# A change to a kernel

A Trainium2 kernel in raw Bass. Each change is traced through the code before it is run; then its result is given, and at the end why.

## The inputs

The reference program's inputs, by name, type and shape:

~~~text
dense_ctx: float32 [2048, 16]
ids: int32 [2048, 27]
tbl_0: float32 [1250, 128]
tbl_1: float32 [1000, 128]
tbl_2: float32 [1250, 128]
tbl_3: float32 [1250, 128]
tbl_4: float32 [1250, 128]
tbl_5: float32 [1250, 128]
tbl_6: float32 [125000, 128]
tbl_7: float32 [12500, 128]
tbl_8: float32 [1000, 128]
tbl_9: float32 [1250, 128]
tbl_10: float32 [12500, 128]
tbl_11: float32 [1250, 128]
tbl_12: float32 [1000, 128]
tbl_13: float32 [1250, 128]
tbl_14: float32 [12500, 128]
tbl_15: float32 [12500, 128]
tbl_16: float32 [12500, 128]
tbl_17: float32 [1000, 128]
tbl_18: float32 [1000, 128]
tbl_19: float32 [1250, 128]
tbl_20: float32 [1000, 128]
tbl_21: float32 [1250, 128]
tbl_22: float32 [1000, 128]
tbl_23: float32 [1250, 128]
tbl_24: float32 [1000, 128]
tbl_25: float32 [1250, 128]
tbl_26: float32 [1250, 128]
W_top1: float32 [367, 512]
b_top1: float32 [512]
W_top2: float32 [512, 256]
b_top2: float32 [256]
W_top3: float32 [256, 1]
~~~

## The kernel

This version passes the check below.

~~~python
from contextlib import ExitStack
import numpy as np
import concourse.bass as bass
from concourse import mybir
P = 128
FEATURES = 27
DIM = 128
BATCH = 2048
CTX = 16
HID1, HID2 = 512, 256
TILES = BATCH // P
GROUP = 4
GROUPS = TILES // GROUP
WIDE = GROUP * P
QUAD = 32
QUADS = P // QUAD
SLOT = 7
TURNS = (FEATURES + 3) // 4
UNIT_SETS = 8
UNIT = UNIT_SETS * QUADS
UNITS = P // UNIT
TURNS_PER_BANK = GROUP * TURNS // 2
WEIGHT_LOADS = 5
def turn_slots(k):
    return min(4, FEATURES - 4 * k)
def tower(nc, ids, tables, ctx_rows, w1, b1, w2, b2, w3, out):
    fp32 = mybir.dt.float32
    ACT = mybir.ActivationFunctionType
    ALU = mybir.AluOpType
    with ExitStack() as stack:
        def sb(name, shape, dt=fp32):
            return stack.enter_context(nc.sbuf_tensor(name, shape, dt))
        def sem(name):
            return stack.enter_context(nc.semaphore(name))
        ids_sb = sb("ids_sb", [P, TILES * FEATURES], mybir.dt.int32)
        ids_now = sb("ids_now", [P, GROUP * FEATURES], mybir.dt.int32)
        rows = sb("rows", [P, GROUP, FEATURES, DIM])
        emb = sb("emb", [P, 2, P, QUAD])
        inter = sb("inter", [P, SLOT, WIDE])
        hid1 = sb("hid1", [P, HID1 // P, WIDE])
        hid2 = sb("hid2", [P, HID2 // P, WIDE])
        w1_sb = sb("w1_sb", [P, SLOT, HID1])
        w2_sb = sb("w2_sb", [P, HID1 // P, HID2])
        w3_sb = sb("w3_sb", [P, HID2 // P])
        b1_sb = sb("b1_sb", [P, HID1 // P])
        b2_sb = sb("b2_sb", [P, HID2 // P])
        ctx_sb = sb("ctx_sb", [P, TILES, CTX])
        ctx_t = sb("ctx_t", [P, BATCH])
        ident = sb("ident", [P, P])
        y_sb = sb("y_sb", [P, TILES])
        ps_t = [stack.enter_context(nc.psum_tensor(f"ps_t{i}", [P, 4, P], fp32)) for i in range(2)]
        ps_g = [stack.enter_context(nc.psum_tensor(f"ps_g{i}", [P, UNIT_SETS, P], fp32)) for i in range(2)]
        ps_h = [stack.enter_context(nc.psum_tensor(f"ps_h{i}", [P, WIDE], fp32)) for i in range(2)]
        ids_in = sem("ids_in")
        ids_staged = sem("ids_staged")
        pool_passed = sem("pool_passed")
        ctx_in = sem("ctx_in")
        weights_in = sem("weights_in")
        ident_zero = sem("ident_zero")
        ident_ready = sem("ident_ready")
        rows_in = [[sem(f"rows_in_{s}_{k}") for k in range(TURNS)] for s in range(GROUP)]
        turn_done = [sem(f"turn_done_{i}") for i in range(2)]
        turn_out = [sem(f"turn_out_{i}") for i in range(2)]
        pads_zero = sem("pads_zero")
        unit_done = [sem(f"unit_done_{i}") for i in range(2)]
        unit_out_dve = sem("unit_out_dve")
        unit_out_act = sem("unit_out_act")
        ctx_turned = sem("ctx_turned")
        ctx_t_ready = sem("ctx_t_ready")
        ctx_placed = sem("ctx_placed")
        layer1_done = sem("layer1_done")
        layer1_out = sem("layer1_out")
        layer2_done = sem("layer2_done")
        layer2_out = sem("layer2_out")
        layer3_done = sem("layer3_done")
        layer3_out = sem("layer3_out")
        out_stored = sem("out_stored")
        block = stack.enter_context(nc.Block())
        @block.sync
        def _(sp):
            sp.dma_start(ids_sb[:, :], ids).then_inc(ids_in, 16)
            sp.dma_start(ctx_sb[:, :, :], ctx_rows).then_inc(ctx_in, 16)
            sp.dma_start(w1_sb[:, :, :], w1).then_inc(weights_in, 16)
            sp.dma_start(w2_sb[:, :, :], w2).then_inc(weights_in, 16)
            sp.dma_start(b1_sb[:, :], b1).then_inc(weights_in, 16)
            sp.dma_start(b2_sb[:, :], b2).then_inc(weights_in, 16)
            sp.dma_start(w3_sb[:, :], w3).then_inc(weights_in, 16)
            sp.wait_ge(layer3_out, GROUPS + 1)
            sp.dma_start(out, y_sb[:, :]).then_inc(out_stored, 16)
            sp.wait_ge(out_stored, 16)
        @block.gpsimd
        def _(pool):
            nc.gpsimd.memset(ident[:, :], 0.0).then_inc(ident_zero, 1)
            pool.wait_ge(ident_zero, 1)
            nc.gpsimd.affine_select(out=ident[:, :], in_=ident[:, :], compare_op=ALU.not_equal, fill=1.0,
                                    base=0, pattern=[[-1, P]], channel_multiplier=1).then_inc(ident_ready, 1)
            pool.wait_ge(ids_in, 16)
            def gather_group(indices, g):
                for s in range(GROUP):
                    if g is not None:
                        last = (s + 1) * TURNS - 1
                        pool.wait_ge(turn_done[last % 2], (g - 1) * TURNS_PER_BANK + (last // 2 + 1))
                        pool.sem_inc(pool_passed, 1)
                    for f in range(FEATURES):
                        at = s * FEATURES + f
                        nc.gpsimd.indirect_dma_start(
                            rows[:, s, f, :], None, tables[f],
                            bass.IndirectOffsetOnAxis(ap=indices[:, at:at + 1], axis=0),
                        ).then_inc(rows_in[s][f // 4], 16)
            gather_group(ids_sb, None)
            with pool.Fori(1, GROUPS) as g:
                last = GROUP * TURNS - 1
                pool.wait_ge(turn_done[last % 2], g * TURNS_PER_BANK)
                pool.sem_inc(pool_passed, 1)
                nc.gpsimd.tensor_copy(ids_now[:, :], ids_sb[:, bass.ds(g * (GROUP * FEATURES), GROUP * FEATURES)]
                                      ).then_inc(ids_staged, 1)
                pool.wait_ge(ids_staged, g)
                pool.sem_inc(pool_passed, 1)
                gather_group(ids_now, g)
        @block.tensor
        def _(pe):
            pe.wait_ge(ident_ready, 1)
            pe.wait_ge(ctx_in, 16)
            for t in range(TILES):
                last = nc.tensor.transpose(ps_g[t // UNIT_SETS][0:CTX, t % UNIT_SETS, :], ctx_sb[:, t, :], ident[:, :])
            last.then_inc(ctx_turned, 1)
            pe.wait_ge(ctx_t_ready, 2)
            pe.wait_ge(pads_zero, 2)
            pe.wait_ge(weights_in, 16 * WEIGHT_LOADS)
            with pe.Fori(0, GROUPS) as g:
                for s in range(GROUP):
                    for k in range(TURNS):
                        turn = s * TURNS + k
                        pe.wait_ge(rows_in[s][k], (g + 1) * (16 * turn_slots(k)))
                        pe.wait_ge(turn_out[turn % 2], g * TURNS_PER_BANK + (turn // 2 + 1))
                        for i in range(turn_slots(k)):
                            last = nc.tensor.transpose(ps_t[turn % 2][:, i, :], rows[:, s, 4 * k + i, :], ident[:, :])
                        last.then_inc(turn_done[turn % 2], 1)
                    for i in range(2):
                        pe.wait_ge(turn_out[i], g * TURNS_PER_BANK + (((s + 1) * TURNS + 1 - i) // 2 + 1))
                    for u in range(UNITS):
                        unit = s * UNITS + u
                        pe.wait_ge(unit_out_dve, g * (GROUP * UNITS) + (unit + 1))
                        pe.wait_ge(unit_out_act, g * (GROUP * UNITS) + (unit + 1))
                        for c in range(UNIT_SETS):
                            b = u * UNIT + c * QUADS
                            last = nc.tensor.matmul(
                                ps_g[unit % 2][:, c, 0:QUADS * FEATURES].rearrange("p (b f) -> p b f", b=QUADS),
                                emb[:, s % 2, b:b + QUADS, :].rearrange("p b f -> p (b f)"),
                                emb[:, s % 2, b:b + QUADS, 0:FEATURES], start=True, stop=True)
                        last.then_inc(unit_done[unit % 2], 1)
                pe.wait_ge(unit_out_dve, (g + 1) * (GROUP * UNITS) + 2)
                pe.wait_ge(unit_out_act, (g + 1) * (GROUP * UNITS) + 2)
                pe.wait_ge(ctx_placed, g + 1)
                for c in range(HID1 // P):
                    if c < 2:
                        pe.wait_ge(layer3_out, g + 1)
                    else:
                        pe.wait_ge(layer1_out, g * (HID1 // P) + (c - 1))
                    for j in range(SLOT):
                        last = nc.tensor.matmul(ps_h[c % 2][:, :], w1_sb[:, j, c * P:(c + 1) * P], inter[:, j, :],
                                                start=(j == 0), stop=(j == SLOT - 1))
                    last.then_inc(layer1_done, 1)
                pe.wait_ge(layer1_out, (g + 1) * (HID1 // P))
                for c in range(HID2 // P):
                    for j in range(HID1 // P):
                        last = nc.tensor.matmul(ps_h[c % 2][:, :], w2_sb[:, j, c * P:(c + 1) * P], hid1[:, j, :],
                                                start=(j == 0), stop=(j == HID1 // P - 1))
                    last.then_inc(layer2_done, 1)
                pe.wait_ge(layer2_out, (g + 1) * (HID2 // P))
                for s in range(GROUP):
                    for j in range(HID2 // P):
                        last = nc.tensor.matmul(ps_h[0][:, s:s + 1], hid2[:, j, s * P:(s + 1) * P], w3_sb[:, j:j + 1],
                                                start=(j == 0), stop=(j == HID2 // P - 1))
                last.then_inc(layer3_done, 1)
        def copy_turn(engine, copy, s, k, g):
            turn, n = s * TURNS + k, turn_slots(k)
            engine.wait_ge(turn_done[turn % 2], g * TURNS_PER_BANK + (turn // 2 + 1))
            copy(emb[:, s % 2, :, 4 * k:4 * k + n], ps_t[turn % 2][:, 0:n, :].rearrange("p f b -> p b f")
                 ).then_inc(turn_out[turn % 2], 1)
        def copy_blocks(copy, unit, which, done):
            for j in which:
                for q in range(QUADS):
                    n = min(SLOT, FEATURES - q * SLOT)
                    to = inter[QUAD * q:QUAD * (q + 1), 0:n, unit * UNIT:(unit + 1) * UNIT]
                    last = copy(to.rearrange("p m (c b) -> p b c m", b=QUADS)[:, j],
                                ps_g[unit % 2][QUAD * j:QUAD * (j + 1), :,
                                               j * FEATURES + q * SLOT:j * FEATURES + q * SLOT + n])
            last.then_inc(done, 1)
        @block.vector
        def _(dve):
            dve.sem_inc(turn_out[0], 1)
            dve.sem_inc(unit_out_dve, 2)
            dve.sem_inc(layer3_out, 1)
            nc.vector.memset(emb[:, :, :, FEATURES:QUAD], 0.0).then_inc(pads_zero, 1)
            nc.vector.memset(inter[P - QUAD:P, SLOT - 1, :], 0.0).then_inc(pads_zero, 1)
            dve.wait_ge(ctx_turned, 1)
            nc.vector.tensor_copy(ctx_t[P - QUAD:P - QUAD + CTX, 0:BATCH // 2],
                                  ps_g[0][0:CTX, :, :].rearrange("p t b -> p (t b)")).then_inc(ctx_t_ready, 1)
            with dve.Fori(0, GROUPS) as g:
                for s in range(GROUP):
                    for k in range(TURNS):
                        if (s * TURNS + k) % 2 == 0:
                            copy_turn(dve, nc.vector.tensor_copy, s, k, g)
                    for unit in range(s * UNITS, (s + 1) * UNITS):
                        dve.wait_ge(unit_done[unit % 2], g * (GROUP * UNITS // 2) + (unit // 2 + 1))
                        copy_blocks(nc.vector.tensor_copy, unit, (0, 1), unit_out_dve)
                dve.wait_ge(layer3_done, g + 1)
                nc.vector.tensor_copy(y_sb[:, bass.ds(g * GROUP, GROUP)], ps_h[0][:, 0:GROUP]).then_inc(layer3_out, 1)
        @block.scalar
        def _(act):
            act.sem_inc(turn_out[1], 1)
            act.sem_inc(unit_out_act, 2)
            act.wait_ge(ctx_turned, 1)
            nc.scalar.copy(ctx_t[P - QUAD:P - QUAD + CTX, BATCH // 2:BATCH],
                           ps_g[1][0:CTX, :, :].rearrange("p t b -> p (t b)")).then_inc(ctx_t_ready, 1)
            act.wait_ge(ctx_t_ready, 2)
            act.wait_ge(pads_zero, 2)
            act.wait_ge(weights_in, 16 * WEIGHT_LOADS)
            with act.Fori(0, GROUPS) as g:
                for s in range(GROUP):
                    for k in range(TURNS):
                        if (s * TURNS + k) % 2 == 1:
                            copy_turn(act, nc.scalar.copy, s, k, g)
                    if s == 0:
                        nc.scalar.copy(inter[P - QUAD:P - QUAD + CTX, SLOT - 1, :],
                                       ctx_t[P - QUAD:P - QUAD + CTX, bass.ds(g * WIDE, WIDE)]).then_inc(ctx_placed, 1)
                    for unit in range(s * UNITS, (s + 1) * UNITS):
                        act.wait_ge(unit_done[unit % 2], g * (GROUP * UNITS // 2) + (unit // 2 + 1))
                        copy_blocks(nc.scalar.copy, unit, (2, 3), unit_out_act)
                for c in range(HID1 // P):
                    act.wait_ge(layer1_done, g * (HID1 // P) + (c + 1))
                    nc.scalar.activation(hid1[:, c, :], ps_h[c % 2][:, :], ACT.Relu, bias=b1_sb[:, c:c + 1]
                                         ).then_inc(layer1_out, 1)
                for c in range(HID2 // P):
                    act.wait_ge(layer2_done, g * (HID2 // P) + (c + 1))
                    nc.scalar.activation(hid2[:, c, :], ps_h[c % 2][:, :], ACT.Relu, bias=b2_sb[:, c:c + 1]
                                         ).then_inc(layer2_out, 1)
def spread_rows(w_top1):
    spread = np.zeros((P, SLOT, HID1), w_top1.dtype)
    first, second = np.triu_indices(FEATURES, k=1)
    spread[QUAD * (second // SLOT) + first, second % SLOT] = w_top1[:len(first)]
    spread[P - QUAD:P - QUAD + CTX, SLOT - 1] = w_top1[len(first):]
    return spread
def kernel(**inputs):
    import concourse.bacc as bacc
    from concourse.bass_utils import run_bass_kernel_spmd
    nc = bacc.Bacc("TRN2", target_bir_lowering=False, num_devices=1)
    arrays = {}
    def dram(name, a):
        arrays[name] = a = np.ascontiguousarray(a)
        return nc.dram_tensor(name, a.shape, mybir.dt.from_np(a.dtype), kind="ExternalInput").ap()
    x = {name: np.asarray(a) for name, a in inputs.items()}
    out = nc.dram_tensor("y", (BATCH, 1), mybir.dt.float32, kind="ExternalOutput").ap()
    tower(
        nc,
        dram("ids", x["ids"].reshape(P, TILES * FEATURES)),
        [dram(f"tbl_{f}", x[f"tbl_{f}"]) for f in range(FEATURES)],
        dram("dense_ctx", x["dense_ctx"].reshape(P, TILES, CTX)),
        dram("w1", spread_rows(x["W_top1"])),
        dram("b1", x["b_top1"].reshape(HID1 // P, P).T),
        dram("w2", x["W_top2"].reshape(HID1 // P, P, HID2).transpose(1, 0, 2)),
        dram("b2", x["b_top2"].reshape(HID2 // P, P).T),
        dram("w3", x["W_top3"].reshape(HID2 // P, P).T),
        out.rearrange("(p t) o -> p (t o)", p=P),
    )
    results = run_bass_kernel_spmd(nc, [arrays], core_ids=[0]).results[0]
    return results["y"]
~~~

## The check

Each version is built for the chip and then run in the instruction-level simulator with its race detector on. The run must end, and the outputs must be finite and agree with the reference within bounds. A version can fail by a data race, a semaphore race, a deadlock, NaN or inf, wrong values, a read of memory that it has not written, or a refusal by the build. The simulator fills memory that was never written with NaN and refuses most reads of bytes that still belong to an earlier tile.

## Change 1, to the kernel above

~~~diff
--- before.py
+++ after.py
@@ -9,22 +9,32 @@
 CTX = 16
 HID1, HID2 = 512, 256
 TILES = BATCH // P
-GROUP = 4
+GROUP = 2
 GROUPS = TILES // GROUP
 WIDE = GROUP * P
 QUAD = 32
 QUADS = P // QUAD
 SLOT = 7
-TURNS = (FEATURES + 3) // 4
 UNIT_SETS = 8
 UNIT = UNIT_SETS * QUADS
-UNITS = P // UNIT
-TURNS_PER_BANK = GROUP * TURNS // 2
-WEIGHT_LOADS = 5
+UNITS = WIDE // UNIT
+SMALL_ROWS = 1000
+CHUNKS = 8
+ROWS_P = SMALL_ROWS // CHUNKS
+SMALL = 8
+LARGE = FEATURES - SMALL
+TURNS = (LARGE + 3) // 4
+GROUP_TURNS = SMALL // 2 + GROUP * TURNS
+PER_BANK = GROUP_TURNS // 2
+CTX_AT = P - QUAD
 def turn_slots(k):
-    return min(4, FEATURES - 4 * k)
-def tower(nc, ids, tables, ctx_rows, w1, b1, w2, b2, w3, out):
-    fp32 = mybir.dt.float32
+    return min(4, LARGE - 4 * k)
+def small_turn(k):
+    return k // 2 if k < SMALL // 2 else k // 2 + TURNS
+def tile_turn(s, k):
+    return SMALL // 4 + k if s == 0 else SMALL // 2 + TURNS + k
+def tower(nc, ids, ids_small, large_tables, small_tables, ctx_t, w1_upper, w1_lower, b1, w2, b2, w3, out):
+    fp32, fp32r, int32 = mybir.dt.float32, mybir.dt.float32r, mybir.dt.int32
     ACT = mybir.ActivationFunctionType
     ALU = mybir.AluOpType
     with ExitStack() as stack:
@@ -32,42 +42,61 @@
             return stack.enter_context(nc.sbuf_tensor(name, shape, dt))
         def sem(name):
             return stack.enter_context(nc.semaphore(name))
-        ids_sb = sb("ids_sb", [P, TILES * FEATURES], mybir.dt.int32)
-        ids_now = sb("ids_now", [P, GROUP * FEATURES], mybir.dt.int32)
-        rows = sb("rows", [P, GROUP, FEATURES, DIM])
-        emb = sb("emb", [P, 2, P, QUAD])
-        inter = sb("inter", [P, SLOT, WIDE])
+        ids_sb = sb("ids_sb", [P, TILES * LARGE], int32)
+        ids_now = sb("ids_now", [P, GROUP, LARGE], int32)
+        rows = sb("rows", [P, GROUP, LARGE, DIM])
+        side = sb("side", [P, BATCH])
+        ids_row = sb("ids_row", [SMALL, WIDE], fp32r)
+        picks = sb("picks", [SMALL, SMALL, P], fp32r)
+        row_no = sb("row_no", [P, CHUNKS])
+        raw = sb("raw", [P, 2, CHUNKS * DIM])
+        low_h = sb("low_h", [P, HID1], fp32r)
+        low_raw = sb("low_raw", [P, HID1])
+        row_int = sb("row_int", [P, CHUNKS], int32)
+        table_h = sb("table_h", [P, SMALL, CHUNKS, DIM], fp32r)
+        table_l = sb("table_l", [P, SMALL, CHUNKS, DIM], fp32r)
+        onehot = sb("onehot", [P, 2, CHUNKS, WIDE], fp32r)
+        emb = sb("emb", [P, WIDE, QUAD])
+        inter_h = sb("inter_h", [P, SLOT, WIDE], fp32r)
+        inter_l = sb("inter_l", [P, SLOT, WIDE], fp32r)
         hid1 = sb("hid1", [P, HID1 // P, WIDE])
         hid2 = sb("hid2", [P, HID2 // P, WIDE])
-        w1_sb = sb("w1_sb", [P, SLOT, HID1])
+        w1_sb = sb("w1_sb", [P, SLOT, HID1], fp32r)
         w2_sb = sb("w2_sb", [P, HID1 // P, HID2])
         w3_sb = sb("w3_sb", [P, HID2 // P])
         b1_sb = sb("b1_sb", [P, HID1 // P])
         b2_sb = sb("b2_sb", [P, HID2 // P])
-        ctx_sb = sb("ctx_sb", [P, TILES, CTX])
-        ctx_t = sb("ctx_t", [P, BATCH])
         ident = sb("ident", [P, P])
         y_sb = sb("y_sb", [P, TILES])
-        ps_t = [stack.enter_context(nc.psum_tensor(f"ps_t{i}", [P, 4, P], fp32)) for i in range(2)]
+        ps_t = [stack.enter_context(nc.psum_tensor(f"ps_t{i}", [P, 4 * P], fp32)) for i in range(2)]
         ps_g = [stack.enter_context(nc.psum_tensor(f"ps_g{i}", [P, UNIT_SETS, P], fp32)) for i in range(2)]
-        ps_h = [stack.enter_context(nc.psum_tensor(f"ps_h{i}", [P, WIDE], fp32)) for i in range(2)]
+        ps_h = stack.enter_context(nc.psum_tensor("ps_h", [P, 2, WIDE], fp32))
+        ps_i = stack.enter_context(nc.psum_tensor("ps_i", [P, 2, WIDE], fp32))
         ids_in = sem("ids_in")
         ids_staged = sem("ids_staged")
         pool_passed = sem("pool_passed")
+        ids_small_in = sem("ids_small_in")
         ctx_in = sem("ctx_in")
         weights_in = sem("weights_in")
-        ident_zero = sem("ident_zero")
-        ident_ready = sem("ident_ready")
+        raw_in = [sem(f"raw_in_{i}") for i in range(2)]
+        raw_high = sem("raw_high")
+        raw_used = sem("raw_used")
+        const_zero = sem("const_zero")
+        const_made = sem("const_made")
+        pads_zero = sem("pads_zero")
+        picks_made = sem("picks_made")
+        row_no_made = sem("row_no_made")
+        low_made = sem("low_made")
+        ids_row_ready = sem("ids_row_ready")
+        ids_spread = [sem(f"ids_spread_{i}") for i in range(2)]
+        onehot_ready = [sem(f"onehot_ready_{i}") for i in range(2)]
+        onehot_used = [sem(f"onehot_used_{i}") for i in range(2)]
         rows_in = [[sem(f"rows_in_{s}_{k}") for k in range(TURNS)] for s in range(GROUP)]
-        turn_done = [sem(f"turn_done_{i}") for i in range(2)]
+        transposed = sem("transposed")
         turn_out = [sem(f"turn_out_{i}") for i in range(2)]
-        pads_zero = sem("pads_zero")
-        unit_done = [sem(f"unit_done_{i}") for i in range(2)]
-        unit_out_dve = sem("unit_out_dve")
-        unit_out_act = sem("unit_out_act")
-        ctx_turned = sem("ctx_turned")
-        ctx_t_ready = sem("ctx_t_ready")
-        ctx_placed = sem("ctx_placed")
+        unit_done = sem("unit_done")
+        unit_high = sem("unit_high")
+        unit_low = sem("unit_low")
         layer1_done = sem("layer1_done")
         layer1_out = sem("layer1_out")
         layer2_done = sem("layer2_done")
@@ -75,12 +104,32 @@
         layer3_done = sem("layer3_done")
         layer3_out = sem("layer3_out")
         out_stored = sem("out_stored")
+        def block_aps(u, j, q, inter):
+            n = min(SLOT, FEATURES - q * SLOT)
+            to = inter[QUAD * q:QUAD * (q + 1), 0:n, u * UNIT:(u + 1) * UNIT]
+            of = ps_g[u % 2][QUAD * j:QUAD * (j + 1), :, j * FEATURES + q * SLOT:j * FEATURES + q * SLOT + n]
+            return to.rearrange("p m (c b) -> p b c m", b=QUADS)[:, j], of
+        def raw_arrived(n):
+            return sum(16 if m < SMALL else 32 for m in range(n % 2, n + 1, 2))
         block = stack.enter_context(nc.Block())
         @block.sync
         def _(sp):
             sp.dma_start(ids_sb[:, :], ids).then_inc(ids_in, 16)
-            sp.dma_start(ctx_sb[:, :, :], ctx_rows).then_inc(ctx_in, 16)
-            sp.dma_start(w1_sb[:, :, :], w1).then_inc(weights_in, 16)
+            sp.dma_start(side[0:SMALL, :].bitcast(int32), ids_small).then_inc(ids_small_in, 16)
+            for n in range(SMALL + SLOT):
+                if n >= 2:
+                    sp.wait_ge(raw_used, n - 1)
+                if n < SMALL:
+                    sp.dma_start(raw[0:ROWS_P, n % 2, :], small_tables[n].rearrange("(p c) d -> p (c d)", c=CHUNKS)
+                                 ).then_inc(raw_in[n % 2], 16)
+                else:
+                    j = n - SMALL
+                    sp.dma_start(raw[:, n % 2, 0:HID1], w1_upper[:, j, :]).then_inc(raw_in[n % 2], 16)
+                    sp.dma_start(raw[:, n % 2, HID1:2 * HID1], w1_lower[:, j, :]).then_inc(raw_in[n % 2], 16)
+                if n == 0:
+                    for copy in range(2):
+                        sp.dma_start(side[CTX_AT + copy * CTX:CTX_AT + (copy + 1) * CTX, :], ctx_t
+                                     ).then_inc(ctx_in, 16)
             sp.dma_start(w2_sb[:, :, :], w2).then_inc(weights_in, 16)
             sp.dma_start(b1_sb[:, :], b1).then_inc(weights_in, 16)
             sp.dma_start(b2_sb[:, :], b2).then_inc(weights_in, 16)
@@ -90,158 +139,294 @@
             sp.wait_ge(out_stored, 16)
         @block.gpsimd
         def _(pool):
-            nc.gpsimd.memset(ident[:, :], 0.0).then_inc(ident_zero, 1)
-            pool.wait_ge(ident_zero, 1)
+            def gather_tile(indices, s):
+                for i in range(LARGE):
+                    nc.gpsimd.indirect_dma_start(
+                        rows[:, s, i, :], None, large_tables[i],
+                        bass.IndirectOffsetOnAxis(ap=indices[:, i:i + 1], axis=0),
+                    ).then_inc(rows_in[s][i // 4], 16)
+            nc.gpsimd.memset(ident[:, :], 0.0).then_inc(const_zero, 1)
+            nc.gpsimd.memset(hid1[0:SMALL, :, :], 0.0).then_inc(const_zero, 1)
+            pool.wait_ge(const_zero, 2)
             nc.gpsimd.affine_select(out=ident[:, :], in_=ident[:, :], compare_op=ALU.not_equal, fill=1.0,
-                                    base=0, pattern=[[-1, P]], channel_multiplier=1).then_inc(ident_ready, 1)
+                                    base=0, pattern=[[-1, P]], channel_multiplier=1).then_inc(const_made, 1)
+            block_of = hid1[0:SMALL, :, :].rearrange("p c d -> p (c d)").rearrange("p (k d) -> p k d", k=SMALL)
+            nc.gpsimd.affine_select(out=block_of, in_=block_of, compare_op=ALU.not_equal, fill=1.0,
+                                    base=0, pattern=[[-1, SMALL], [0, P]], channel_multiplier=1).then_inc(const_made, 1)
+            nc.gpsimd.iota(row_int[:, :], pattern=[[1, CHUNKS]], base=0,
+                           channel_multiplier=CHUNKS).then_inc(const_made, 1)
             pool.wait_ge(ids_in, 16)
-            def gather_group(indices, g):
+            for s in range(GROUP):
+                gather_tile(ids_sb[:, s * LARGE:(s + 1) * LARGE], s)
+            with pool.Fori(1, GROUPS) as g:
                 for s in range(GROUP):
-                    if g is not None:
-                        last = (s + 1) * TURNS - 1
-                        pool.wait_ge(turn_done[last % 2], (g - 1) * TURNS_PER_BANK + (last // 2 + 1))
-                        pool.sem_inc(pool_passed, 1)
-                    for f in range(FEATURES):
-                        at = s * FEATURES + f
-                        nc.gpsimd.indirect_dma_start(
-                            rows[:, s, f, :], None, tables[f],
-                            bass.IndirectOffsetOnAxis(ap=indices[:, at:at + 1], axis=0),
-                        ).then_inc(rows_in[s][f // 4], 16)
-            gather_group(ids_sb, None)
-            with pool.Fori(1, GROUPS) as g:
-                last = GROUP * TURNS - 1
-                pool.wait_ge(turn_done[last % 2], g * TURNS_PER_BANK)
-                pool.sem_inc(pool_passed, 1)
-                nc.gpsimd.tensor_copy(ids_now[:, :], ids_sb[:, bass.ds(g * (GROUP * FEATURES), GROUP * FEATURES)]
-                                      ).then_inc(ids_staged, 1)
-                pool.wait_ge(ids_staged, g)
-                pool.sem_inc(pool_passed, 1)
-                gather_group(ids_now, g)
+                    pool.wait_ge(transposed, (g - 1) * (GROUP * TURNS) + (s + 1) * TURNS)
+                    pool.sem_inc(pool_passed, 1)
+                    nc.gpsimd.tensor_copy(ids_now[:, s, :], ids_sb[:, bass.ds(g * (GROUP * LARGE) + s * LARGE, LARGE)]
+                                          ).then_inc(ids_staged, 1)
+                    pool.wait_ge(ids_staged, (g - 1) * GROUP + (s + 1))
+                    pool.sem_inc(pool_passed, 1)
+                    gather_tile(ids_now[:, s, :], s)
         @block.tensor
         def _(pe):
-            pe.wait_ge(ident_ready, 1)
-            pe.wait_ge(ctx_in, 16)
-            for t in range(TILES):
-                last = nc.tensor.transpose(ps_g[t // UNIT_SETS][0:CTX, t % UNIT_SETS, :], ctx_sb[:, t, :], ident[:, :])
-            last.then_inc(ctx_turned, 1)
-            pe.wait_ge(ctx_t_ready, 2)
-            pe.wait_ge(pads_zero, 2)
-            pe.wait_ge(weights_in, 16 * WEIGHT_LOADS)
-            with pe.Fori(0, GROUPS) as g:
-                for s in range(GROUP):
-                    for k in range(TURNS):
-                        turn = s * TURNS + k
-                        pe.wait_ge(rows_in[s][k], (g + 1) * (16 * turn_slots(k)))
-                        pe.wait_ge(turn_out[turn % 2], g * TURNS_PER_BANK + (turn // 2 + 1))
-                        for i in range(turn_slots(k)):
-                            last = nc.tensor.transpose(ps_t[turn % 2][:, i, :], rows[:, s, 4 * k + i, :], ident[:, :])
-                        last.then_inc(turn_done[turn % 2], 1)
-                    for i in range(2):
-                        pe.wait_ge(turn_out[i], g * TURNS_PER_BANK + (((s + 1) * TURNS + 1 - i) // 2 + 1))
-                    for u in range(UNITS):
-                        unit = s * UNITS + u
-                        pe.wait_ge(unit_out_dve, g * (GROUP * UNITS) + (unit + 1))
-                        pe.wait_ge(unit_out_act, g * (GROUP * UNITS) + (unit + 1))
-                        for c in range(UNIT_SETS):
-                            b = u * UNIT + c * QUADS
-                            last = nc.tensor.matmul(
-                                ps_g[unit % 2][:, c, 0:QUADS * FEATURES].rearrange("p (b f) -> p b f", b=QUADS),
-                                emb[:, s % 2, b:b + QUADS, :].rearrange("p b f -> p (b f)"),
-                                emb[:, s % 2, b:b + QUADS, 0:FEATURES], start=True, stop=True)
-                        last.then_inc(unit_done[unit % 2], 1)
-                pe.wait_ge(unit_out_dve, (g + 1) * (GROUP * UNITS) + 2)
-                pe.wait_ge(unit_out_act, (g + 1) * (GROUP * UNITS) + 2)
-                pe.wait_ge(ctx_placed, g + 1)
-                for c in range(HID1 // P):
-                    if c < 2:
-                        pe.wait_ge(layer3_out, g + 1)
-                    else:
-                        pe.wait_ge(layer1_out, g * (HID1 // P) + (c - 1))
+            def spread_ids(k, g):
+                nc.tensor.matmul(ps_i[:, k % 2, :], picks[:, k, :], ids_row[:, :], start=True, stop=True
+                                 ).then_inc(ids_spread[k % 2], 1)
+            def look_up_small(k, g):
+                turn = small_turn(k)
+                pe.wait_ge(onehot_ready[k % 2], g * (SMALL // 2) + (k // 2 + 1))
+                if k % 2 == 0:
+                    pe.wait_ge(turn_out[turn % 2], g * PER_BANK + (turn // 2 + 1))
+                to = ps_t[turn % 2][:, (k % 2) * WIDE:(k % 2 + 1) * WIDE]
+                for c in range(CHUNKS):
+                    for part in (table_h, table_l):
+                        last = nc.tensor.matmul(to, part[0:ROWS_P, k, c, :], onehot[0:ROWS_P, k % 2, c, :],
+                                                start=(c == 0 and part is table_h),
+                                                stop=(c == CHUNKS - 1 and part is table_l))
+                last.then_inc(onehot_used[k % 2], 1)
+            def transpose_tile(s, g):
+                for k in range(TURNS):
+                    turn = tile_turn(s, k)
+                    pe.wait_ge(rows_in[s][k], (g + 1) * (16 * turn_slots(k)))
+                    pe.wait_ge(turn_out[turn % 2], g * PER_BANK + (turn // 2 + 1))
+                    for i in range(turn_slots(k)):
+                        last = nc.tensor.transpose(ps_t[turn % 2][:, i * P:(i + 1) * P], rows[:, s, 4 * k + i, :],
+                                                   ident[:, :])
+                    last.then_inc(transposed, 1)
+            def layer1(c, g):
+                if c == 0:
+                    pe.wait_ge(unit_low, (g + 1) * UNITS + 2)
+                    pe.wait_ge(layer3_out, g + 1)
+                if c >= 2:
+                    pe.wait_ge(layer1_out, g * (HID1 // P) + (c - 1))
+                for part in (inter_h, inter_l):
                     for j in range(SLOT):
-                        last = nc.tensor.matmul(ps_h[c % 2][:, :], w1_sb[:, j, c * P:(c + 1) * P], inter[:, j, :],
-                                                start=(j == 0), stop=(j == SLOT - 1))
-                    last.then_inc(layer1_done, 1)
-                pe.wait_ge(layer1_out, (g + 1) * (HID1 // P))
-                for c in range(HID2 // P):
-                    for j in range(HID1 // P):
-                        last = nc.tensor.matmul(ps_h[c % 2][:, :], w2_sb[:, j, c * P:(c + 1) * P], hid1[:, j, :],
-                                                start=(j == 0), stop=(j == HID1 // P - 1))
-                    last.then_inc(layer2_done, 1)
+                        last = nc.tensor.matmul(ps_h[:, c % 2, :], w1_sb[:, j, c * P:(c + 1) * P], part[:, j, :],
+                                                start=(j == 0 and part is inter_h),
+                                                stop=(j == SLOT - 1 and part is inter_l))
+                last.then_inc(layer1_done, 1)
+            def layer2(c, g):
+                if c == 0:
+                    pe.wait_ge(layer1_out, (g + 1) * (HID1 // P))
+                for j in range(HID1 // P):
+                    last = nc.tensor.matmul(ps_h[:, c, :], w2_sb[:, j, c * P:(c + 1) * P], hid1[:, j, :],
+                                            start=(j == 0), stop=(j == HID1 // P - 1))
+                last.then_inc(layer2_done, 1)
+            def layer3(g):
                 pe.wait_ge(layer2_out, (g + 1) * (HID2 // P))
                 for s in range(GROUP):
                     for j in range(HID2 // P):
-                        last = nc.tensor.matmul(ps_h[0][:, s:s + 1], hid2[:, j, s * P:(s + 1) * P], w3_sb[:, j:j + 1],
+                        last = nc.tensor.matmul(ps_h[:, 0, s:s + 1], hid2[:, j, s * P:(s + 1) * P], w3_sb[:, j:j + 1],
                                                 start=(j == 0), stop=(j == HID2 // P - 1))
                 last.then_inc(layer3_done, 1)
-        def copy_turn(engine, copy, s, k, g):
-            turn, n = s * TURNS + k, turn_slots(k)
-            engine.wait_ge(turn_done[turn % 2], g * TURNS_PER_BANK + (turn // 2 + 1))
-            copy(emb[:, s % 2, :, 4 * k:4 * k + n], ps_t[turn % 2][:, 0:n, :].rearrange("p f b -> p b f")
-                 ).then_inc(turn_out[turn % 2], 1)
-        def copy_blocks(copy, unit, which, done):
-            for j in which:
-                for q in range(QUADS):
-                    n = min(SLOT, FEATURES - q * SLOT)
-                    to = inter[QUAD * q:QUAD * (q + 1), 0:n, unit * UNIT:(unit + 1) * UNIT]
-                    last = copy(to.rearrange("p m (c b) -> p b c m", b=QUADS)[:, j],
-                                ps_g[unit % 2][QUAD * j:QUAD * (j + 1), :,
-                                               j * FEATURES + q * SLOT:j * FEATURES + q * SLOT + n])
-            last.then_inc(done, 1)
+            layers_behind = {0: lambda g: layer1(0, g), 1: lambda g: layer1(1, g), 2: lambda g: layer1(2, g),
+                             3: lambda g: layer1(3, g), 5: lambda g: layer2(0, g), 6: lambda g: layer2(1, g),
+                             7: layer3}
+            def look_up(g, first):
+                for k in range(SMALL):
+                    if first:
+                        pe.wait_ge(raw_used, k + 1)
+                    look_up_small(k, g)
+                    if k + 2 < SMALL:
+                        spread_ids(k + 2, g)
+                    if not first and k in layers_behind:
+                        layers_behind[k](g - 1)
+                    if k == SMALL // 2 - 1:
+                        transpose_tile(0, g)
+                transpose_tile(1, g)
+            def multiply(g, last_group):
+                if not last_group:
+                    pe.wait_ge(ids_row_ready, g + 2)
+                    for k in range(2):
+                        spread_ids(k, g + 1)
+                for i in range(2):
+                    pe.wait_ge(turn_out[i], (g + 1) * PER_BANK + 1)
+                for u in range(UNITS):
+                    pe.wait_ge(unit_low, g * UNITS + (u + 1))
+                    for c in range(UNIT_SETS):
+                        b = u * UNIT + c * QUADS
+                        last = nc.tensor.matmul(
+                            ps_g[u % 2][:, c, 0:QUADS * FEATURES].rearrange("p (b f) -> p b f", b=QUADS),
+                            emb[:, b:b + QUADS, :].rearrange("p b f -> p (b f)"),
+                            emb[:, b:b + QUADS, 0:FEATURES], start=True, stop=True)
+                    last.then_inc(unit_done, 1)
+            pe.wait_ge(const_made, 3)
+            pe.wait_ge(picks_made, 1)
+            pe.wait_ge(ids_row_ready, 1)
+            for k in range(2):
+                spread_ids(k, 0)
+            look_up(0, True)
+            pe.wait_ge(pads_zero, 1)
+            multiply(0, False)
+            pe.wait_ge(raw_used, SMALL + SLOT)
+            pe.wait_ge(weights_in, 16 * 4)
+            with pe.Fori(1, GROUPS - 1) as g:
+                look_up(g, False)
+                multiply(g, False)
+            look_up(GROUPS - 1, False)
+            multiply(GROUPS - 1, True)
+            for c in range(HID1 // P):
+                layer1(c, GROUPS - 1)
+            for c in range(HID2 // P):
+                layer2(c, GROUPS - 1)
+            layer3(GROUPS - 1)
+        @block.scalar
+        def _(act):
+            def copy_small(k, g):
+                turn = small_turn(k)
+                act.wait_ge(onehot_used[1], g * (SMALL // 2) + (k // 2 + 2))
+                nc.scalar.copy(emb[:, :, LARGE + k:LARGE + k + 2], ps_t[turn % 2][:, :].rearrange("p (f b) -> p b f", f=2)
+                               ).then_inc(turn_out[turn % 2], 1)
+            def copy_tile(s, g):
+                for k in range(TURNS):
+                    turn, n = tile_turn(s, k), turn_slots(k)
+                    act.wait_ge(transposed, g * (GROUP * TURNS) + (s * TURNS + k + 1))
+                    nc.scalar.copy(emb[:, s * P:(s + 1) * P, 4 * k:4 * k + n],
+                                   ps_t[turn % 2][:, 0:n * P].rearrange("p (f b) -> p b f", f=n)
+                                   ).then_inc(turn_out[turn % 2], 1)
+            def layer1_act(c, g):
+                act.wait_ge(layer1_done, g * (HID1 // P) + (c + 1))
+                nc.scalar.activation(hid1[:, c, :], ps_h[:, c % 2, :], ACT.Relu, bias=b1_sb[:, c:c + 1]
+                                     ).then_inc(layer1_out, 1)
+            def layer2_act(c, g):
+                act.wait_ge(layer2_done, g * (HID2 // P) + (c + 1))
+                nc.scalar.activation(hid2[:, c, :], ps_h[:, c, :], ACT.Relu, bias=b2_sb[:, c:c + 1]
+                                     ).then_inc(layer2_out, 1)
+            def layer3_act(g):
+                act.wait_ge(layer3_done, g + 1)
+                nc.scalar.copy(y_sb[:, bass.ds(g * GROUP, GROUP)], ps_h[:, 0, 0:GROUP]).then_inc(layer3_out, 1)
+            layers_behind = {0: lambda g: layer1_act(0, g), 1: lambda g: layer1_act(1, g),
+                             2: lambda g: layer1_act(2, g), 3: lambda g: layer1_act(3, g),
+                             5: lambda g: layer2_act(0, g), 6: lambda g: layer2_act(1, g), 7: layer3_act}
+            def look_up(g, first):
+                for k in range(SMALL):
+                    if k % 2 == 1:
+                        copy_small(k - 1, g)
+                    if not first and k in layers_behind:
+                        layers_behind[k](g - 1)
+                    if k == SMALL // 2 - 1:
+                        copy_tile(0, g)
+                copy_tile(1, g)
+            def high_parts(g):
+                for u in range(UNITS):
+                    act.wait_ge(unit_done, g * UNITS + (u + 1))
+                    if u == 0:
+                        nc.scalar.copy(inter_h[CTX_AT:P, SLOT - 1, :], side[CTX_AT:P, bass.ds(g * WIDE, WIDE)])
+                    for j in range(QUADS):
+                        for q in range(QUADS):
+                            to, of = block_aps(u, j, q, inter_h)
+                            last = nc.scalar.copy(to, of)
+                        last.then_inc(unit_high, 1)
+            act.sem_inc(turn_out[0], 1)
+            act.sem_inc(turn_out[1], 1)
+            act.sem_inc(layer3_out, 1)
+            for n in range(SMALL + SLOT):
+                act.wait_ge(raw_in[n % 2], raw_arrived(n))
+                if n < SMALL:
+                    nc.scalar.copy(table_h[0:ROWS_P, n, :, :].rearrange("p c d -> p (c d)"), raw[0:ROWS_P, n % 2, :]
+                                   ).then_inc(raw_high, 1)
+                else:
+                    nc.scalar.copy(w1_sb[:, n - SMALL, :], raw[:, n % 2, 0:HID1])
+                    act.wait_ge(raw_used, n)
+                    nc.scalar.copy(low_h[:, :], raw[:, n % 2, HID1:2 * HID1]).then_inc(raw_high, 1)
+            act.wait_ge(ctx_in, 32)
+            act.wait_ge(weights_in, 16 * 4)
+            look_up(0, True)
+            high_parts(0)
+            with act.Fori(1, GROUPS - 1) as g:
+                look_up(g, False)
+                high_parts(g)
+            look_up(GROUPS - 1, False)
+            high_parts(GROUPS - 1)
+            for c in range(HID1 // P):
+                layer1_act(c, GROUPS - 1)
+            for c in range(HID2 // P):
+                layer2_act(c, GROUPS - 1)
+            layer3_act(GROUPS - 1)
         @block.vector
         def _(dve):
-            dve.sem_inc(turn_out[0], 1)
-            dve.sem_inc(unit_out_dve, 2)
-            dve.sem_inc(layer3_out, 1)
-            nc.vector.memset(emb[:, :, :, FEATURES:QUAD], 0.0).then_inc(pads_zero, 1)
-            nc.vector.memset(inter[P - QUAD:P, SLOT - 1, :], 0.0).then_inc(pads_zero, 1)
-            dve.wait_ge(ctx_turned, 1)
-            nc.vector.tensor_copy(ctx_t[P - QUAD:P - QUAD + CTX, 0:BATCH // 2],
-                                  ps_g[0][0:CTX, :, :].rearrange("p t b -> p (t b)")).then_inc(ctx_t_ready, 1)
-            with dve.Fori(0, GROUPS) as g:
-                for s in range(GROUP):
-                    for k in range(TURNS):
-                        if (s * TURNS + k) % 2 == 0:
-                            copy_turn(dve, nc.vector.tensor_copy, s, k, g)
-                    for unit in range(s * UNITS, (s + 1) * UNITS):
-                        dve.wait_ge(unit_done[unit % 2], g * (GROUP * UNITS // 2) + (unit // 2 + 1))
-                        copy_blocks(nc.vector.tensor_copy, unit, (0, 1), unit_out_dve)
-                dve.wait_ge(layer3_done, g + 1)
-                nc.vector.tensor_copy(y_sb[:, bass.ds(g * GROUP, GROUP)], ps_h[0][:, 0:GROUP]).then_inc(layer3_out, 1)
-        @block.scalar
-        def _(act):
-            act.sem_inc(turn_out[1], 1)
-            act.sem_inc(unit_out_act, 2)
-            act.wait_ge(ctx_turned, 1)
-            nc.scalar.copy(ctx_t[P - QUAD:P - QUAD + CTX, BATCH // 2:BATCH],
-                           ps_g[1][0:CTX, :, :].rearrange("p t b -> p (t b)")).then_inc(ctx_t_ready, 1)
-            act.wait_ge(ctx_t_ready, 2)
-            act.wait_ge(pads_zero, 2)
-            act.wait_ge(weights_in, 16 * WEIGHT_LOADS)
-            with act.Fori(0, GROUPS) as g:
-                for s in range(GROUP):
-                    for k in range(TURNS):
-                        if (s * TURNS + k) % 2 == 1:
-                            copy_turn(act, nc.scalar.copy, s, k, g)
-                    if s == 0:
-                        nc.scalar.copy(inter[P - QUAD:P - QUAD + CTX, SLOT - 1, :],
-                                       ctx_t[P - QUAD:P - QUAD + CTX, bass.ds(g * WIDE, WIDE)]).then_inc(ctx_placed, 1)
-                    for unit in range(s * UNITS, (s + 1) * UNITS):
-                        act.wait_ge(unit_done[unit % 2], g * (GROUP * UNITS // 2) + (unit // 2 + 1))
-                        copy_blocks(nc.scalar.copy, unit, (2, 3), unit_out_act)
-                for c in range(HID1 // P):
-                    act.wait_ge(layer1_done, g * (HID1 // P) + (c + 1))
-                    nc.scalar.activation(hid1[:, c, :], ps_h[c % 2][:, :], ACT.Relu, bias=b1_sb[:, c:c + 1]
-                                         ).then_inc(layer1_out, 1)
-                for c in range(HID2 // P):
-                    act.wait_ge(layer2_done, g * (HID2 // P) + (c + 1))
-                    nc.scalar.activation(hid2[:, c, :], ps_h[c % 2][:, :], ACT.Relu, bias=b2_sb[:, c:c + 1]
-                                         ).then_inc(layer2_out, 1)
-def spread_rows(w_top1):
-    spread = np.zeros((P, SLOT, HID1), w_top1.dtype)
-    first, second = np.triu_indices(FEATURES, k=1)
-    spread[QUAD * (second // SLOT) + first, second % SLOT] = w_top1[:len(first)]
-    spread[P - QUAD:P - QUAD + CTX, SLOT - 1] = w_top1[len(first):]
-    return spread
+            def cast_ids(g):
+                nc.vector.tensor_copy(ids_row[:, :], side[0:SMALL, bass.ds(g * WIDE, WIDE)].bitcast(int32)
+                                      ).then_inc(ids_row_ready, 1)
+            def compare(k, g):
+                dve.wait_ge(ids_spread[k % 2], g * (SMALL // 2) + (k // 2 + 1))
+                dve.wait_ge(onehot_used[k % 2], g * (SMALL // 2) + (k // 2 + 1))
+                nc.vector.tensor_tensor(
+                    onehot[0:ROWS_P, k % 2, :, :],
+                    ps_i[0:ROWS_P, k % 2, :].unsqueeze(1).to_broadcast([ROWS_P, CHUNKS, WIDE]),
+                    row_no[0:ROWS_P, :].unsqueeze(2).to_broadcast([ROWS_P, CHUNKS, WIDE]),
+                    ALU.is_equal).then_inc(onehot_ready[k % 2], 1)
+            def split_table(n):
+                dve.wait_ge(raw_high, n + 1)
+                nc.vector.tensor_tensor(
+                    table_l[0:ROWS_P, n, :, :].rearrange("p c d -> p (c d)"), raw[0:ROWS_P, n % 2, :],
+                    table_h[0:ROWS_P, n, :, :].rearrange("p c d -> p (c d)").bitcast(fp32),
+                    ALU.subtract).then_inc(raw_used, 1)
+            def split_weights(j):
+                n = SMALL + j
+                dve.wait_ge(raw_high, n + 1)
+                nc.vector.tensor_tensor(low_raw[:, :], raw[:, n % 2, HID1:2 * HID1], low_h[:, :].bitcast(fp32),
+                                        ALU.subtract).then_inc(low_made, 1)
+                dve.wait_ge(low_made, j + 1)
+                nc.vector.tensor_tensor(w1_sb[:, j, :], w1_sb[:, j, :].bitcast(fp32), low_raw[:, :], ALU.add
+                                        ).then_inc(raw_used, 1)
+            def low_parts(g, last_group):
+                for u in range(UNITS):
+                    for j in range(QUADS):
+                        dve.wait_ge(unit_high, g * (UNITS * QUADS) + (u * QUADS + j + 1))
+                        if u == 0 and j == 0:
+                            nc.vector.tensor_tensor(
+                                inter_l[CTX_AT:P, SLOT - 1, :], side[CTX_AT:P, bass.ds(g * WIDE, WIDE)],
+                                inter_h[CTX_AT:P, SLOT - 1, :].bitcast(fp32), ALU.subtract)
+                        for q in range(QUADS):
+                            to, of = block_aps(u, j, q, inter_l)
+                            high, _ = block_aps(u, j, q, inter_h)
+                            last = nc.vector.tensor_tensor(to, of, high.bitcast(fp32), ALU.subtract)
+                    last.then_inc(unit_low, 1)
+                    if not last_group and u in (1, 4):
+                        compare(u // 4, g + 1)
+            dve.sem_inc(onehot_used[0], 1)
+            dve.sem_inc(onehot_used[1], 1)
+            dve.sem_inc(unit_low, 2)
+            dve.wait_ge(const_made, 3)
+            nc.vector.tensor_copy(picks[:, :, :], hid1[0:SMALL, :, :].rearrange("p c d -> p (c d)")
+                                  .rearrange("p (k d) -> p k d", k=SMALL)).then_inc(picks_made, 1)
+            nc.vector.tensor_copy(row_no[:, :], row_int[:, :]).then_inc(row_no_made, 1)
+            dve.wait_ge(ids_small_in, 16)
+            cast_ids(0)
+            nc.vector.memset(emb[:, :, FEATURES:QUAD], 0.0).then_inc(pads_zero, 1)
+            dve.wait_ge(row_no_made, 1)
+            for k in range(SMALL - 2):
+                compare(k, 0)
+                split_table(k)
+            for k in range(SMALL - 2, SMALL):
+                split_table(k)
+            for j in range(SLOT):
+                split_weights(j)
+            for k in range(SMALL - 2, SMALL):
+                compare(k, 0)
+            cast_ids(1)
+            dve.wait_ge(ctx_in, 32)
+            low_parts(0, False)
+            with dve.Fori(1, GROUPS - 1) as g:
+                for k in range(2, SMALL):
+                    compare(k, g)
+                cast_ids(g + 1)
+                low_parts(g, False)
+            for k in range(2, SMALL):
+                compare(k, GROUPS - 1)
+            low_parts(GROUPS - 1, True)
+def spread_rows(w_top1, order):
+    upper = np.zeros((P, SLOT, HID1), w_top1.dtype)
+    lower = np.zeros((P, SLOT, HID1), w_top1.dtype)
+    place = np.argsort(order)
+    first, second = (place[i] for i in np.triu_indices(FEATURES, k=1))
+    n, m = np.minimum(first, second), np.maximum(first, second)
+    upper[QUAD * (m // SLOT) + n, m % SLOT] = w_top1[:len(first)]
+    lower[QUAD * (n // SLOT) + m, n % SLOT] = w_top1[:len(first)]
+    upper[CTX_AT:CTX_AT + CTX, SLOT - 1] = w_top1[len(first):]
+    lower[CTX_AT + CTX:P, SLOT - 1] = w_top1[len(first):]
+    return upper, lower
 def kernel(**inputs):
     import concourse.bacc as bacc
     from concourse.bass_utils import run_bass_kernel_spmd
@@ -251,13 +436,21 @@
         arrays[name] = a = np.ascontiguousarray(a)
         return nc.dram_tensor(name, a.shape, mybir.dt.from_np(a.dtype), kind="ExternalInput").ap()
     x = {name: np.asarray(a) for name, a in inputs.items()}
+    tables = [x[f"tbl_{f}"] for f in range(FEATURES)]
+    small = [f for f in range(FEATURES) if len(tables[f]) == SMALL_ROWS]
+    large = [f for f in range(FEATURES) if len(tables[f]) != SMALL_ROWS]
+    upper, lower = spread_rows(x["W_top1"], large + small)
     out = nc.dram_tensor("y", (BATCH, 1), mybir.dt.float32, kind="ExternalOutput").ap()
+    by_tile = x["ids"].reshape(P, TILES, FEATURES)
     tower(
         nc,
-        dram("ids", x["ids"].reshape(P, TILES * FEATURES)),
-        [dram(f"tbl_{f}", x[f"tbl_{f}"]) for f in range(FEATURES)],
-        dram("dense_ctx", x["dense_ctx"].reshape(P, TILES, CTX)),
-        dram("w1", spread_rows(x["W_top1"])),
+        dram("ids", by_tile[:, :, large].reshape(P, TILES * LARGE)),
+        dram("ids_small", by_tile[:, :, small].transpose(2, 1, 0).reshape(SMALL, BATCH)),
+        [dram(f"tbl_{f}", tables[f]) for f in large],
+        [dram(f"tbl_{f}", tables[f]) for f in small],
+        dram("dense_ctx", x["dense_ctx"].reshape(P, TILES, CTX).transpose(2, 1, 0).reshape(CTX, BATCH)),
+        dram("w1_upper", upper),
+        dram("w1_lower", lower),
         dram("b1", x["b_top1"].reshape(HID1 // P, P).T),
         dram("w2", x["W_top2"].reshape(HID1 // P, P, HID2).transpose(1, 0, 2)),
         dram("b2", x["b_top2"].reshape(HID2 // P, P).T),
~~~

### Trace

1. The hunks, in order.
- Constants: GROUP 4→2, so GROUPS=8, WIDE=256, UNITS=8, LARGE=19, SMALL=8, TURNS=5, GROUP_TURNS=14, PER_BANK=7.
- Buffers: `side`, `ids_row`, `picks`, `raw`, `table_h/l`, `onehot`, `inter_h/l`, one `emb`; `ps_h` and `ps_i` become [P, 2, 256] each.
- Semaphores: `raw_*`, `onehot_*`, `ids_spread`, `transposed`, `unit_high`, `unit_low`.
- Sync: streams eight tables and seven w1 slots through `raw`, plus two ctx copies.
- Pool: constants, then gathers of 19 features per tile.
- PE: one-hot lookups, transposes, products, layers one group behind.
- ACT and DVE: high and low parts, compares, splits.
- Host: reordered features, upper and lower w1.

2. Space. SBUF bytes per partition: ids 1368, rows 19456, side 8192, ids_row 1024, picks 4096, raw 8192, low_h and low_raw 4096, row numbers 64, tables 65536, onehot 16384, emb 32768, inter 14336, hid 6144, w1 14336, w2 4096, the rest about 616. The sum is about 200700 bytes, some 12 KiB below the 208 KiB that the Trainium skill's SBUF page gives as usable. PSUM: ps_t takes 2 banks, ps_g 4, ps_h 1, ps_i 1: all 8. It fits.

3. Raw stream. Sync waits `raw_used` n-1 before filling slot n%2, so slot n-2 is finished. `raw_arrived(8)` = 4*16+32 = 96, with no later DMA of that parity in flight. `raw_high` rises once per n. ACT waits `raw_used` n before overwriting `low_h`, so its reader in `split_weights` is done. `low_made` separates the two DVE operations. `weights_in` gets four loads, 64. Closed.

4. Start-up deadlock? ACT must finish all 15 raw steps before its first `copy_small`. PE can run lookups 0 to 3 (turns 0 and 1, one credit each), spreads ids 4 and 5, then stops at turn 2 for `turn_out[0]` ≥ 2. DVE performs `compare(k, 0)` only for k up to 5 before all splits; compare(5) needs `onehot_used[1]` ≥ 3, met by lookups 1 and 3 plus the credit. All splits then run, ACT leaves its loop, and turns 0 and 1 are copied. compare(6) follows after. No cycle.

5. Turn numbering. Lookups use turns 0, 1, tile 0 uses 2..6, lookups 7, 8, tile 1 uses 9..13. Turn 7 at g waits `turn_out[1]` ≥ 7g+4, the credit plus turns 1, 3, 5. After group g each bank holds 7(g+1)+1, as `multiply` expects. `copy_small(0)` waits `onehot_used[1]` ≥ 4g+2, after lookup 1. Counts match at g=0, a middle g and g=7.

6. Single `emb`: can ACT overwrite it while PE multiplies? The copy for g+1 follows ACT's `unit_done` waits for all eight units of g. Pads come from DVE and PE waits `pads_zero`. Closed.

7. Gather reuse. Pool waits `transposed` ≥ 10(g-1)+5(s+1), after which rows and `ids_now` of tile s have been consumed. `ids_staged` counts 2(g-1)+s+1. Closed.

8. Units. PE waits `unit_low` ≥ 8g+u+1 with credit 2, so unit u-2 is drained. ACT reads quadrant j of `ps_g[u % 2]`; DVE waits `unit_high` for that j. ACT is then at a later quadrant of the bank, and the Trainium skill's PSUM page says different quadrants may be accessed together. Each DVE subtract takes only one PSUM input. Layer 1 of g waits `unit_low` 8(g+1)+2. Closed.

9. Values. picks row k spreads id k; row_no = 8p+c matches `(p c) d`. Upper entry (m, n) and lower entry (n, m) never share a place, since m≠n; the symmetric product lets w1 carry high and low halves. Context occupies slot 6 of partitions 96..127, all written by the two copies. Columns are tile-major on every path. Matmul fp32r operands are all written as fp32r. No wrong value appears.

10. `ps_h` is one tensor: 2*256*4 = 2048 bytes, one bank, where the old code had two banks. `layer1(0)` writes `ps_h[:, 0, :]` and increments `layer1_done`; ACT then reads `ps_h[:, c % 2, :]` on all partitions. Can PE write the other half meanwhile? `layer1(1)` has only `if c >= 2: pe.wait_ge(layer1_out, ...)`, so c=1 waits for nothing from ACT. In the tail, `layer1(c, GROUPS - 1)` runs back to back: 14 matmuls of c=1 start as c=0 ends, exactly when ACT begins reading. For c=2 the wait is `layer1_out` ≥ 4g+1, which leaves ACT's read of c=1 open beside it. Bytes differ, the accumulation group of half 0 has ended, so bit clearing does no harm. The bank and all four quadrants are the same, however.

11. `ps_i` likewise is one bank. PE issues `spread_ids(k + 2)` after lookup k; DVE may still be in `compare(k + 1)`, reading the other half. PE waited only `onehot_ready` for k. For k=2, spread 4 writes half 0 while compare 3 reads half 1; no semaphore orders them.

12. Do these count? The Trainium skill's PSUM page says two engines on one bank × quadrant at once raise a collision even at disjoint columns, and asks for guarding by bank × quadrant rather than by address. Step 8 keeps that rule for `ps_g`; `ps_h` and `ps_i` do not. A detector that works by bytes alone would see no overlap, which is the remaining doubt.

13. Weighing. Counts, start-up, space and values close. The unordered same-bank pairs remain: `ps_i` is met first, in the first lookups, and `ps_h` follows in every group. The forecast is a PSUM bank conflict, with a pass possible should disjoint columns of a bank be accepted.

Verdict before the run: it fails with a data race (chance of passing: 46 in 100).

### Result

The version failed with a data race.

~~~text
PsumBankConflict: PSUM bank conflict (core 0): DVE READ(ps_i) and the earlier PE WRITE(ps_i) both use PSUM bank 7, partitions 0-31, and nothing orders them: the earlier instruction is PE instruction #2 and engine DVE is only synchronized with PE instructions through #1.
Prior Instruction I-388 :  PE Matmult out=[dt.float32@ps_i_set+256:[[512, 128], [1, 256]]] in=[dt.float32r@ids_row_set:[[256, 8], [1, 256]], dt.float32r@picks_set+128:[[1024, 8], [1, 128]]] start_tensor_calc=True stop_tensor_calc=True tile_size=(32, 128) tile_position=(0, 0)  update:S[ids_spread_1]++1
Current Instruction I-2224 : DVE TensorTensor wait:S[onehot_used_0]>=1 out=[dt.float32r@onehot_set:[[4096, 125], [1, 2048]]] in=[dt.float32@ps_i_set:[[512, 125], [0, 8], [1, 256]], dt.float32@row_no_set:[[8, 125], [1, 8], [0, 256]]] op=AluOpType.is_equal  update:S[onehot_ready_0]++1
~~~

## Trying a fix

Step 11 found it. In bank 7, I-388 is `spread_ids(1, 0)`, PE #2, and I-2224 is `compare(0, 0)`, synchronized only through #1. Both halves must be spread before either is compared, and both compared before refilling. Step 10's `ps_h` needs the same alternation, layer 2 included.

~~~diff
--- before.py
+++ after.py
@@ -198,6 +198,6 @@
                     pe.wait_ge(unit_low, (g + 1) * UNITS + 2)
                     pe.wait_ge(layer3_out, g + 1)
-                if c >= 2:
-                    pe.wait_ge(layer1_out, g * (HID1 // P) + (c - 1))
+                if c >= 1:
+                    pe.wait_ge(layer1_out, g * (HID1 // P) + c)
                 for part in (inter_h, inter_l):
                     for j in range(SLOT):
@@ -209,4 +209,6 @@
                 if c == 0:
                     pe.wait_ge(layer1_out, (g + 1) * (HID1 // P))
+                else:
+                    pe.wait_ge(layer2_out, g * (HID2 // P) + c)
                 for j in range(HID1 // P):
                     last = nc.tensor.matmul(ps_h[:, c, :], w2_sb[:, j, c * P:(c + 1) * P], hid1[:, j, :],
@@ -228,5 +230,6 @@
                         pe.wait_ge(raw_used, k + 1)
                     look_up_small(k, g)
-                    if k + 2 < SMALL:
+                    if k % 2 == 1 and k + 2 < SMALL:
+                        spread_ids(k + 1, g)
                         spread_ids(k + 2, g)
                     if not first and k in layers_behind:
@@ -350,5 +353,5 @@
                                       ).then_inc(ids_row_ready, 1)
             def compare(k, g):
-                dve.wait_ge(ids_spread[k % 2], g * (SMALL // 2) + (k // 2 + 1))
+                dve.wait_ge(ids_spread[1], g * (SMALL // 2) + (k // 2 + 1))
                 dve.wait_ge(onehot_used[k % 2], g * (SMALL // 2) + (k // 2 + 1))
                 nc.vector.tensor_tensor(
~~~

Each compare now follows both spreads of its pair, and PE refills only after both `onehot_ready` waits. PE enters the other half of `ps_h` only after ACT's read. At start-up, spreads 4 and 5 still precede tile 0's blocked turn, so the six early compares and all splits finish. ACT reaches each newly awaited activation without needing later PE work. Counts close; a hidden numeric or ordering fault is the main risk. Chance of passing: 84 in 100.

The patched version passed the check.

The run confirms the ordering under the simulator's bank rule; the patched version was not run on a chip. The patch cures the fault on `ps_i` by moving the spreads behind the odd lookup, after PE's `onehot_ready` waits for both halves, and by making every compare wait for `ids_spread[1]`; for `ps_h` it adds waits between the engines. The word "must" in the plan above is too strong: every spread has to be ordered against every compare, but spreading and comparing one half at a time would also do that. The pairwise order is this patch's choice. It gives up spreading one half of `ps_i` while the other is compared, and layer matmuls beside ACT's read of the other half of `ps_h`. Spreads for k+1 and k+2 could already follow the odd `onehot_ready` wait, before that lookup. No run tested the `ps_h` hunks alone.

## Why change 1 failed

The deciding rule, from the Trainium skill's PSUM page, is to guard by bank and quadrant, not by address. Before the change `ps_i` did not exist, and each `ps_h` tensor filled its own 2048-byte bank, so waits kept per buffer were also waits per bank.

On a chip, that page reports that a TensorE write and a VectorE read overlapping in one bank and quadrant raise `PSUM_COLLISION`, disjoint columns included, and the reader mostly gets wrong data.

The trace in hindsight. The forecast was right. Steps 11 and 12 decided it: one bank for `ps_i`, and guarding by bank rather than by address.
- Step 13, "in the first lookups": the reported pair is `spread_ids(1, 0)` with `compare(0, 0)`, before any lookup.
- Step 11, "PE waited only `onehot_ready` for k": at k=2 of group 0 PE also waits `raw_used` ≥ 3 and `turn_out[1]` ≥ 1. Neither covers `compare(3, 0)`, so its pair stays open.

The result settles step 12's doubt: the checker counts banks, not bytes. Step 10's `ps_h` fault was not the one reported; the patched version lacks it, since `layer1` waits `layer1_out` ≥ 4g+c for c ≥ 1 and `layer2(1)` waits `layer2_out` ≥ 2g+1.

To carry over. When two PSUM buffers are merged into halves of one 2 KiB bank, check that any two accesses to the bank by different engines, to the same half or not, are ordered wherever they touch the same 32-partition quadrant; semaphores kept per half do not by themselves ensure that.
